# FFN moved from fp32 matmuls to three bf16 parts against sign weights, with DMA transposes and SBUF buffers resized to make room

A Trainium2 kernel in Tile, reviewed for correctness before it was run.

## The reference

~~~python
import numpy as np
import jax
import jax.numpy as jnp
def _softmax(x, axis=-1):
    return jax.nn.softmax(x, axis=axis)
def _gelu(x):
    return jax.nn.gelu(x, approximate=True)
def _silu(x):
    return jax.nn.silu(x)
def _sigmoid(x):
    return jax.nn.sigmoid(x)
def _layernorm(x, axis=-1, eps=1e-05):
    m = jnp.mean(x, axis=axis, keepdims=True)
    v = jnp.var(x, axis=axis, keepdims=True)
    return (x - m) / jnp.sqrt(v + eps)
def _scatter_add(tgt, idx, src, axis=0):
    return tgt.at[idx].add(src)
def _segment_sum(src, seg, n):
    return jax.ops.segment_sum(src, seg, n)
kernel_name = 'mk_seq_postln_d1_jaxref_r2_810fc7'
def setup_inputs(seed: int=0):
    np.random.seed(seed)
    _w = jnp.asarray
    def _L0_attn_setup():
        import jax, jax.numpy as jnp
        import numpy as np
        NUM_HEADS = 16
        key = jax.random.key(seed)
        kx, kq, kk, kv = jax.random.split(key, 4)
        N, S, D = (2, 2048, 512)
        scale = 1.0 / np.sqrt(D)
        x = jax.random.normal(kx, (N, S, D), dtype=jnp.float32)
        Wq = jax.random.normal(kq, (D, D), dtype=jnp.float32) * scale
        Wk = jax.random.normal(kk, (D, D), dtype=jnp.float32) * scale
        Wv = jax.random.normal(kv, (D, D), dtype=jnp.float32) * scale
        return {'x': x, 'Wq': Wq, 'Wk': Wk, 'Wv': Wv}
    _L0_attn_in = _L0_attn_setup()
    def _L0_ffn_setup():
        import jax, jax.numpy as jnp
        import numpy as np
        MAX_VAL = 100.0
        key = jax.random.key(seed)
        k1, k2, k3 = jax.random.split(key, 3)
        B, S, D_IN, D_OUT = (4, 4096, 512, 512)
        x = jax.random.normal(k1, (B, S, D_IN), dtype=jnp.float32)
        weights = jax.random.normal(k2, (D_OUT, D_IN), dtype=jnp.float32)
        scale = jnp.ones((D_OUT,), dtype=jnp.float32)
        bias = jax.random.normal(k3, (D_OUT,), dtype=jnp.float32)
        return {'x': x, 'weights': weights, 'scale': scale, 'bias': bias}
    _L0_ffn_in = _L0_ffn_setup()
    _d = {'L0_attn_x': _L0_attn_in['x'], 'L0_attn_Wq': _L0_attn_in['Wq'], 'L0_attn_Wk': _L0_attn_in['Wk'], 'L0_attn_Wv': _L0_attn_in['Wv'], 'L0_ffn_weights': _L0_ffn_in['weights'], 'L0_ffn_scale': _L0_ffn_in['scale'], 'L0_ffn_bias': _L0_ffn_in['bias']}
    _x0 = _d['L0_attn_x']
    _d['L0_attn_x'] = jax.random.normal(jax.random.fold_in(jax.random.key(seed), 1), (4, 2048, 512), dtype=_x0.dtype)
    del _x0
    return _d
def reference(L0_attn_x, L0_attn_Wq, L0_attn_Wk, L0_attn_Wv, L0_ffn_weights, L0_ffn_scale, L0_ffn_bias):
    def _L0_attn_ref(x, Wq, Wk, Wv):
        import jax, jax.numpy as jnp
        import numpy as np
        NUM_HEADS = 16
        N, S, D = x.shape
        H = NUM_HEADS
        hd = D // H
        q = (x @ Wq.T).reshape(N, S, H, hd).transpose(0, 2, 1, 3)
        k = (x @ Wk.T).reshape(N, S, H, hd).transpose(0, 2, 1, 3)
        v = (x @ Wv.T).reshape(N, S, H, hd).transpose(0, 2, 1, 3)
        energy = jnp.einsum('nhqd,nhkd->nhqk', q, k)
        attn = jax.nn.softmax(energy / jnp.sqrt(jnp.float32(hd)), axis=3)
        out = jnp.einsum('nhql,nhld->nhqd', attn, v)
        return out.transpose(0, 2, 1, 3).reshape(N, S, D)
    def _L0_ffn_ref(x, weights, scale, bias):
        import jax, jax.numpy as jnp
        import numpy as np
        MAX_VAL = 100.0
        w = (weights >= 0.0).astype(x.dtype) * 2.0 - 1.0
        y = jnp.einsum('bsi,oi->bso', x, w)
        y = y * scale + bias
        y = jnp.clip(y, -MAX_VAL, MAX_VAL)
        return y
    x = L0_attn_x
    x = _layernorm(x + _L0_attn_ref(x, L0_attn_Wq, L0_attn_Wk, L0_attn_Wv), axis=-1)
    x = _layernorm(x + _L0_ffn_ref(x, L0_ffn_weights, L0_ffn_scale, L0_ffn_bias), axis=-1)
    return x
_drawn_inputs = setup_inputs
def setup_inputs(seed=0):
    import zlib
    import numpy as np
    out = dict(_drawn_inputs(seed))
    spreads = {'L0_ffn_scale': (1.0, 0.2)}
    factors = {}
    for name, (base, spread) in spreads.items():
        noise = np.random.default_rng([zlib.crc32(name.encode()), seed]).standard_normal(out[name].shape)
        drawn = base * np.exp(spread * noise) if base else spread * noise
        out[name] = jnp.asarray(drawn.astype(out[name].dtype))
    for name, factor in factors.items():
        out[name] = (out[name] * factor).astype(out[name].dtype)
    return out
~~~

## The kernel before

This version passed the check below.

~~~python
import math
from collections import defaultdict
from contextlib import ExitStack
import concourse.bass as bass
import concourse.tile as tile
from concourse import mybir
from concourse.bass import ds, ts
from concourse.masks import make_identity
from concourse._compat import with_exitstack
F32 = mybir.dt.float32
BF16 = mybir.dt.bfloat16
AF = mybir.ActivationFunctionType
ALU = mybir.AluOpType
AX = mybir.AxisListType
PSUM = bass.MemoryType.PSUM
@with_exitstack
def kernel_body(
    ctx: ExitStack,
    tc: tile.TileContext,
    x: bass.AP,
    wq: bass.AP,
    wk: bass.AP,
    wv: bass.AP,
    w_ffn: bass.AP,
    ffn_scale: bass.AP,
    ffn_bias: bass.AP,
    out: bass.AP,
):
    nc = tc.nc
    B, S, D = x.shape
    P = 128
    H = 16
    HD = D // H
    HG = 4
    NG = H // HG
    DC = D // P
    QB = 512
    NQB = S // QB
    NTQ = QB // P
    NT = S // P
    NKB = S // QB
    EPS = 1e-5
    MAX_VAL = 100.0
    SM_SCALE = 1.0 / math.sqrt(HD)
    STEPS = NQB * NT
    THIRDS = (0, 172, 344, D)
    LEAD = NT + 6
    ctx.enter_context(tc.manual_schedule())
    const = ctx.enter_context(tc.tile_pool(name="const", bufs=1))
    xpool = ctx.enter_context(tc.tile_pool(name="xpool", bufs=2))
    stage = ctx.enter_context(tc.tile_pool(name="stage", bufs=4))
    mpool = ctx.enter_context(tc.tile_pool(name="mpool", bufs=2))
    cpool = ctx.enter_context(tc.tile_pool(name="cpool", bufs=2))
    dram = ctx.enter_context(tc.tile_pool(name="dram", bufs=1, space=bass.MemoryType.DRAM))
    xtpool = ctx.enter_context(tc.tile_pool(name="xtpool", bufs=NQB))
    kpool = ctx.enter_context(tc.tile_pool(name="kpool", bufs=2))
    qpool = ctx.enter_context(tc.tile_pool(name="qpool", bufs=3))
    vpool = ctx.enter_context(tc.tile_pool(name="vpool", bufs=2))
    ppool = ctx.enter_context(tc.tile_pool(name="ppool", bufs=4))
    apool = ctx.enter_context(tc.tile_pool(name="apool", bufs=2))
    work = ctx.enter_context(tc.tile_pool(name="work", bufs=2))
    once = ctx.enter_context(tc.tile_pool(name="once", bufs=1))
    small = ctx.enter_context(tc.tile_pool(name="small", bufs=2))
    psum = ctx.enter_context(tc.tile_pool(name="psum", bufs=1, space=PSUM))
    ps = psum.tile([P, 8, QB], F32, name="ps")
    clock = {"PE": 0.0, "ACT": 0.0, "DVE": 0.0}
    free_at = [0.0] * 8
    form = [None]
    def take():
        i = min(range(8), key=lambda k: free_at[k])
        clock["PE"] = max(clock["PE"], free_at[i])
        free_at[i] = math.inf
        return i
    def runs(shape, us):
        clock["PE"] += us + (0.1 if form[0] != shape else 0.0)
        form[0] = shape
    def spend(engine, us, ready=0.0):
        clock[engine] = max(clock[engine], ready) + us
        return clock[engine]
    def give(i, engine, us):
        free_at[i] = spend(engine, us, clock["PE"] + 0.2) + 0.1
    def cols_of(i, a, b):
        return ps[:, i, : a * b].rearrange("p (a b) -> p a b", a=a)
    ident = const.tile([P, P], F32, name="ident")
    make_identity(nc, ident)
    ones_bf = const.tile([P, P], BF16, name="ones_bf")
    nc.vector.memset(ones_bf, 1.0)
    ones = const.tile([P, HD], F32, name="ones")
    nc.vector.memset(ones, 1.0)
    power = const.tile([P, NTQ], F32, name="power")
    nc.vector.memset(power, -0.5)
    eps_t = const.tile([P, 1], F32, name="eps_t")
    nc.vector.memset(eps_t, EPS)
    split = [const.tile([P, NTQ, HG, HD], BF16, name=f"split{i}") for i in range(2)]
    for t in split:
        nc.gpsimd.memset(t, 0.0)
    def load_weight(w, name):
        if name == "ws":
            raw = xpool.tile([P, DC, D], F32, tag="xg", name="raw_ws")
        else:
            raw = ppool.tile([P, DC, D], F32, tag="p", name=f"raw_{name}")
        rows = w.rearrange("(c p) i -> p c i", p=P)
        for cols in [slice(0, D)] if name in ("wv", "ws") else [ts(ic, P) for ic in range(DC)]:
            nc.scalar.dma_start(out=raw[:, :, cols], in_=rows[:, :, cols])
        return raw
    wT = {}
    def transpose_weight(name, ic):
        if ic == 0:
            wT[name] = const.tile([P, DC, D], F32, name=f"{name}T")
        i = take()
        pt = cols_of(i, DC, P)
        for oc in range(DC):
            nc.tensor.transpose(pt[:, oc, :], raws[name][:, oc, ts(ic, P)], ident)
        runs("full", 0.44)
        nc.scalar.copy(wT[name][:, ic, :].rearrange("p (c o) -> p c o", c=DC), pt)
        give(i, "ACT", 0.6)
    def sign_weights():
        ws = raws["ws"]
        nc.gpsimd.tensor_scalar(ws, ws, 0.0, 2.0, ALU.is_ge, ALU.mult)
        for oc in range(DC):
            nc.gpsimd.tensor_scalar(
                ws[:, oc, :], ws[:, oc, :], 1.0, scale_t[:, oc : oc + 1], ALU.subtract, ALU.mult
            )
    raws = {n: load_weight(w, n) for n, w in (("wk", wk), ("wq", wq))}
    scale_t = const.tile([P, DC], F32, name="scale_t")
    bias_bc = const.tile([P, D], F32, name="bias_bc")
    def load_rest():
        for n, w in (("wv", wv), ("ws", w_ffn)):
            raws[n] = load_weight(w, n)
        nc.sync.dma_start(out=scale_t, in_=ffn_scale.rearrange("(c p) -> p c", p=P))
        nc.sync.dma_start(out=bias_bc, in_=ffn_bias.partition_broadcast(P))
    xT = {}
    xin = {}
    res = {}
    xg = {}
    xc = {}
    kT = {}
    qT = {}
    vv = {}
    negm = {}
    parts = {}
    acc = {}
    last_p = {}
    outs = {}
    rec = {}
    sums_of = {}
    coming = [(b, g, j) for b in range(B) for g in range(NQB) for j in range(NTQ)]
    def load_x():
        if coming:
            b, g, j = coming.pop(0)
            xin[b, g, j] = stage.tile([P, D], F32, tag="xs", name="xs")
            nc.sync.dma_start(out=xin[b, g, j], in_=x[b, ds(g * QB + j * P, P), :])
    def transpose_x(b, g, j):
        if j == 0:
            xT[b, g] = xtpool.tile([P, DC, QB], F32, tag="xT", name=f"xT_{b}_{g}")
        xs = xin.pop((b, g, j))
        i = take()
        pt = cols_of(i, DC, P)
        for c in range(DC):
            nc.tensor.transpose(pt[:, c, :], xs[:, ts(c, P)], ident)
        runs("full", 0.44)
        nc.scalar.copy(xT[b, g][:, :, ts(j, P)], pt)
        give(i, "ACT", 0.6)
        load_x()
    def piece(lhs, rhs, dst):
        i = take()
        pp = ps[:, i, :P]
        for c in range(DC):
            nc.tensor.matmul(
                pp, lhsT=lhs(c), rhs=rhs(c), start=(c == 0), stop=(c == DC - 1)
            )
        runs("full", 0.89)
        nc.scalar.copy(dst, pp)
        give(i, "ACT", 0.27)
    def tokens(n, t):
        return lambda c: xT[n // NG, t // NTQ][:, c, ts(t % NTQ, P)]
    def weights(name, n):
        return lambda c: wT[name][:, c, ts(n % NG, P)]
    def project_k(n, t):
        if n not in kT:
            kT[n] = kpool.tile([P, S], F32, tag="kT", name="kT")
        piece(weights("wk", n), tokens(n, t), kT[n][:, ts(t, P)])
    def project_q(n, t):
        qb, j = divmod(t, NTQ)
        if (n, qb) not in qT:
            qT[n, qb] = qpool.tile([P, QB], F32, tag="qT", name="qT")
        piece(weights("wq", n), tokens(n, t), qT[n, qb][:, ts(j, P)])
    def project_v(n, t):
        if n not in vv:
            vv[n] = vpool.tile([P, NT, P], F32, tag="vv", name="vv")
        piece(tokens(n, t), weights("wv", n), vv[n][:, t, :])
    def max_unit(n, qb, u, between):
        qc, kb = divmod(u, NKB)
        if u == 0:
            parts[n, qb] = small.tile([P, NTQ, HG, NKB], F32, tag="part", name="part")
        part = parts[n, qb]
        if n == qb == 0:
            kb, qc = divmod(u, NTQ)
        banks = [take() for _ in range(HG)]
        for h in range(HG):
            rows = slice(h * HD, (h + 1) * HD)
            nc.tensor.matmul(
                ps[:, banks[h], :], lhsT=qT[n, qb][rows, ts(qc, P)],
                rhs=kT[n][rows, ts(kb, QB)], start=True, stop=True,
            )
        runs("rows", 0.86)
        def row_max(h, src):
            nc.vector.tensor_reduce(
                part[:, qc, h : h + 1, kb], src, AX.X, ALU.max, negate=True
            )
        for h in range(HG - 1):
            row_max(h, ps[:, banks[h], :])
            give(banks[h], "DVE", 0.6)
            if h == 0 and between is not None:
                max_parts(*between, banks[h])
                give(banks[h], "DVE", 1.25)
        moved = mpool.tile([P, QB], F32, tag="moved", name="moved")
        nc.scalar.copy(moved, ps[:, banks[-1], :])
        give(banks[-1], "ACT", 0.6)
        def later():
            row_max(HG - 1, moved)
            spend("DVE", 0.6, clock["ACT"])
        return later
    def max_parts(n, qb, i):
        part = parts.pop((n, qb))
        nm = cols_of(i, NTQ, HG)
        sp = split[qb % 2]
        nc.vector.tensor_reduce(nm, part, AX.X, ALU.min)
        nc.vector.tensor_copy(sp[:, :, :, 0], nm)
        nc.vector.tensor_tensor(nm, nm, sp[:, :, :, 0], ALU.subtract)
        nc.vector.tensor_copy(sp[:, :, :, 1], nm)
        nc.vector.tensor_tensor(sp[:, :, :, 2], nm, sp[:, :, :, 1], ALU.subtract)
        negm[n, qb] = small.tile([P, QB], BF16, tag="negm", name="negm")
        nc.sync.dma_start_transpose(
            out=negm[n, qb].rearrange("p (t q) -> p t q", t=NTQ),
            in_=sp.rearrange("p t h d -> p (t h d)"),
        )
    def is_last(n, qb):
        return n == B * NG - 1 and qb == NQB - 1
    def scores(n, qb, kc):
        banks = [take() for _ in range(HG)]
        for h in range(HG):
            rows = slice(h * HD, (h + 1) * HD)
            nc.tensor.matmul(
                ps[:, banks[h], :], lhsT=ones_bf[rows, :], rhs=negm[n, qb][rows, :],
                start=True, stop=False,
            )
        for h in range(HG):
            rows = slice(h * HD, (h + 1) * HD)
            nc.tensor.matmul(
                ps[:, banks[h], :], lhsT=kT[n][rows, ts(kc, P)], rhs=qT[n, qb][rows, :],
                start=False, stop=True,
            )
        runs("rows", 1.08)
        p = ppool.tile([P, HG, QB], F32, tag="p", name="p")
        for h in range(HG):
            nc.scalar.activation(p[:, h, :], ps[:, banks[h], :], AF.Exp, scale=SM_SCALE)
            give(banks[h], "ACT", 0.49)
        return p
    def weighted(pair):
        b = take()
        pb = ps[:, b, :]
        for i, (n, qb, kc, p) in enumerate(pair):
            for h in range(HG):
                cols = slice(h * HD, (h + 1) * HD)
                nc.tensor.matmul(
                    pb[cols, :], lhsT=vv[n][:, kc, cols], rhs=p[:, h, :],
                    start=(i == 0), stop=(i == 1),
                )
        runs("cols", 1.75)
        n, qb, kc, _ = pair[0]
        if is_last(n, qb) and kc >= NT // 2:
            last_sums(pair)
        if kc == 0:
            outs[n, qb] = once.tile([P, QB], F32, tag="oT", name="oT", bufs=2)
            nc.vector.tensor_copy(outs[n, qb], pb)
        else:
            nc.vector.tensor_tensor(outs[n, qb], pb, outs[n, qb], ALU.add)
        give(b, "DVE", 0.6)
    def add_up(n, qb, kc, p, before):
        if kc == 1:
            acc[n, qb] = apool.tile([P, HG, QB], F32, tag="acc", name="acc")
        if 0 < kc < (NT // 2 if is_last(n, qb) else NT - 1):
            a = acc[n, qb]
            nc.gpsimd.tensor_tensor(a, before if kc == 1 else a, p, ALU.add)
        if kc == NT - 1:
            last_p[n, qb] = p
    def ones_times(b, p, start, stop):
        for h in range(HG):
            nc.tensor.matmul(
                ps[h * HD : (h + 1) * HD, b, :], lhsT=ones, rhs=p[:, h, :],
                start=start, stop=stop,
            )
        runs("cols", 0.86)
    sums = []
    def last_sums(pair):
        for n, qb, kc, p in pair:
            if kc == NT // 2:
                sums.append(take())
            ones_times(sums[0], p, kc == NT // 2, kc == NT - 1)
            if kc == NT - 3:
                ones_times(sums[0], acc.pop((n, qb)), False, False)
    def denominators(n, qb):
        if is_last(n, qb):
            b = sums[0]
        else:
            b = take()
            ones_times(b, last_p.pop((n, qb)), True, False)
            ones_times(b, acc.pop((n, qb)), False, True)
        dT = once.tile([P, QB], F32, tag="dT", name="dT")
        nc.scalar.copy(dT, ps[:, b, :])
        give(b, "ACT", 0.6)
        acc[n, qb] = dT
        if not is_last(n, qb):
            columns_of_sums(n, qb)
            at(step[0] + 2, reciprocals, n, qb)
    def turn_back(src):
        i = take()
        pt = cols_of(i, NTQ, P)
        for t in range(NTQ):
            nc.tensor.transpose(pt[:, t, :], src[:, ts(t, P)], ident)
        runs("full", 0.44)
        return i, pt.rearrange("p t (h r) -> p t h r", h=HG)
    def columns_of_sums(n, qb):
        dT = acc.pop((n, qb))
        rows = dram.tile([HG, QB], F32, tag="sums", name="sums", bufs=2)
        nc.sync.dma_start(out=rows, in_=dT.rearrange("(h r) q -> h r q", h=HG)[:, 0, :])
        sums_of[n, qb] = small.tile([P, HG * NTQ], F32, tag="sums", name="sums")
        with nc.allow_non_contiguous_dma(reason="2048 single sums"):
            nc.sync.dma_start(
                out=sums_of[n, qb], in_=rows.rearrange("h (t p) -> p (h t)", p=P)
            )
    def reciprocals(n, qb):
        rec[n, qb] = small.tile([P, NTQ, HG, 1], F32, tag="rec", name="rec")
        if is_last(n, qb):
            i, pd = turn_back(acc.pop((n, qb)))
            nc.vector.reciprocal(rec[n, qb], pd[:, :, :, 0:1])
            give(i, "DVE", 0.3)
        else:
            by_head = sums_of.pop((n, qb)).rearrange("p (h t) -> p t h", h=HG)
            nc.vector.reciprocal(rec[n, qb][:, :, :, 0], by_head)
    def load_columns(n, qb):
        b, g = divmod(n, NG)
        if n == B * NG - 1:
            return
        xc[n, qb] = cpool.tile([P, NTQ, P], F32, tag="xc", name="xc")
        nc.sync.dma_start(
            out=xc[n, qb],
            in_=x[b, ds(qb * QB, QB), ts(g, P)].rearrange("(j p) d -> p j d", p=P),
        )
    def add_attention(n, qb):
        b, g = divmod(n, NG)
        i, pt = turn_back(outs.pop((n, qb)))
        by = rec.pop((n, qb)).to_broadcast([P, NTQ, HG, HD])
        nc.vector.tensor_tensor(pt, pt, by, ALU.mult)
        last = n == B * NG - 1
        cols = xg[b, qb][:, :, ts(g, P)] if last else xc.pop((n, qb))
        heads = cols.rearrange("p t (h r) -> p t h r", h=HG)
        nc.vector.tensor_tensor(heads, pt, heads, ALU.add)
        give(i, "DVE", 1.25)
        if last:
            return
        if g == 0:
            res[b, qb] = dram.tile([QB, D], F32, tag=f"res{qb}", name=f"res_{b}_{qb}", bufs=2)
        nc.sync.dma_start(
            out=res[b, qb][:, ts(g, P)].rearrange("(j p) d -> p j d", p=P), in_=cols
        )
    class Finish:
        def __init__(self, b, g):
            self.b, self.g = b, g
            self.mv, self.rs, self.nb, self.nT, self.rows_rs = {}, {}, {}, {}, {}
        def load_last(self):
            rows = ds(self.g * QB, QB)
            t = xtpool.tile([P, NTQ, D], F32, tag="xT", name="xg_last")
            done = slice(0, (NG - 1) * P)
            nc.sync.dma_start(
                out=t[:, :, done],
                in_=res.pop((self.b, self.g))[:, done].rearrange("(j p) d -> p j d", p=P),
            )
            nc.sync.dma_start(
                out=t[:, :, done.stop :],
                in_=x[self.b, rows, done.stop :].rearrange("(j p) d -> p j d", p=P),
            )
            xg[self.b, self.g] = t
        def load(self):
            xg[self.b, self.g] = xpool.tile([P, NTQ, D], F32, tag="xg", name="xg")
            nc.sync.dma_start(
                out=xg[self.b, self.g],
                in_=res.pop((self.b, self.g)).rearrange("(j p) d -> p j d", p=P),
            )
        def row(self, j):
            return xg[self.b, self.g][:, j, :]
        def stats(self, i, j):
            if j == 0:
                self.mv[i] = small.tile([P, NTQ, 2], F32, tag=f"mv{i}", name="mv")
            st = small.tile([P, 6], F32, tag="st", name="st")
            nc.vector.bn_stats(st, self.row(j))
            nc.vector.bn_aggr(self.mv[i][:, j, :], st)
            spend("DVE", 0.85)
        def rstd(self, i, a=0, z=NTQ):
            ve = small.tile([P, z - a], F32, tag=f"ve{z - a}", name="ve")
            nc.scalar.activation(ve, self.mv[i][:, a:z, 1], AF.Identity, bias=eps_t)
            rs = small.tile([P, z - a], F32, tag=f"rs{i}{z - a}", name="rs", bufs=4 // (z - a) + 1)
            nc.gpsimd.tensor_tensor(rs, ve, power[:, a:z], ALU.pow)
            for j in range(a, z):
                self.rs[i, j] = rs[:, j - a : j - a + 1]
            self.rows_rs[i, a] = rs
        def shift(self, i, a=0, z=NTQ):
            neg = small.tile([P, z - a], F32, tag=f"neg{z - a}", name="neg")
            nc.scalar.activation(neg, self.rows_rs.pop((i, a)), AF.Identity, scale=-1.0)
            nb = small.tile([P, z - a], F32, tag=f"nb{i}{z - a}", name="nb", bufs=4 // (z - a) + 1)
            for j in range(a, z):
                self.nb[i, j] = nb[:, j - a : j - a + 1]
                nc.scalar.activation(
                    self.nb[i, j], self.mv[i][:, j, 0:1], AF.Identity,
                    scale=neg[:, j - a : j - a + 1],
                )
            spend("ACT", 0.25 + 0.2 * (z - a))
        def norm(self, i, j):
            nc.scalar.activation(
                self.row(j), self.row(j), AF.Identity,
                bias=self.nb[i, j], scale=self.rs[i, j],
            )
            spend("ACT", 0.8)
        def turn(self, j):
            i = take()
            pt = cols_of(i, DC, P)
            for c in range(DC):
                nc.tensor.transpose(pt[:, c, :], self.row(j)[:, ts(c, P)], ident)
            runs("full", 0.44)
            self.nT[j] = work.tile([P, DC, P], F32, tag="nT", name="nT", bufs=4)
            nc.scalar.copy(self.nT[j], pt)
            give(i, "ACT", 0.6)
        def ffn(self, j, third):
            cols = slice(0, D) if third is None else slice(THIRDS[third], THIRDS[third + 1])
            i = take()
            py = ps[:, i, : cols.stop - cols.start]
            for c in range(DC):
                nc.tensor.matmul(
                    py, lhsT=self.nT[j][:, c, :], rhs=wT["ws"][:, c, cols],
                    start=(c == 0), stop=(c == DC - 1),
                )
            runs("full", 6.8e-3 * (cols.stop - cols.start))
            nc.vector.tensor_tensor(py, py, bias_bc[:, cols], ALU.add)
            nc.vector.tensor_scalar(py, py, MAX_VAL, -MAX_VAL, ALU.min, ALU.max)
            dst = self.row(j)[:, cols]
            nc.vector.tensor_tensor(dst, dst, py, ALU.add)
            give(i, "DVE", 0.5 + 3.1e-3 * (cols.stop - cols.start))
        def store_tile(self, j):
            nc.sync.dma_start(
                out=out[self.b, ds(self.g * QB + j * P, P), :], in_=self.row(j)
            )
        def store(self):
            nc.sync.dma_start(
                out=out[self.b, ds(self.g * QB, QB), :].rearrange("(j p) d -> p j d", p=P),
                in_=xg.pop((self.b, self.g)),
            )
    N = B * NG
    total = N * STEPS
    ahead = {}
    behind = defaultdict(list)
    tasks = {"col": [], "small": [], "big": []}
    def at(step, f, *args):
        behind[step].append(lambda: f(*args))
    def task(kind, first, last, f, *args, after=None, gap=1):
        tasks[kind].append((last, first, len(tasks[kind]), f, args, after, gap))
        return kind, len(tasks[kind]) - 1
    def finish(b, qb, a, every, w, lag):
        f = Finish(b, qb)
        at(a, f.load)
        for j in range(NTQ):
            at(a + 2 + j, f.stats, 1, j)
        at(a + 6, f.rstd, 1)
        at(a + 7 + lag, f.shift, 1)
        for j in range(NTQ):
            t = a + 8 + lag + every * j
            at(t, f.norm, 1, j)
            turned = task("small", t + 1, t + 3, f.turn, j)
            for k in range(3):
                task("big", t + 2, t + w, f.ffn, j, k, after=turned)
            at(t + w, f.stats, 2, j)
        e = a + 9 + lag + every * (NTQ - 1) + w
        at(e, f.rstd, 2)
        at(e + 1 + lag, f.shift, 2)
        for j in range(NTQ):
            at(e + 2 + lag + j, f.norm, 2, j)
        at(e + 5 + lag, f.store)
    def finish_last(qb, last):
        f = Finish(B - 1, qb)
        at(last - 9, f.load_last)
        a = last + 7
        late = qb == NQB - 2
        for j in range(NTQ):
            at(a + j // 2, f.stats, 1, j)
        at(a + 2, f.rstd, 1)
        at(a + 4, f.shift, 1)
        ffns = []
        for j in range(NTQ):
            t = a + 5 + (j if late else 2 * j)
            by = t + 6
            at(t, f.norm, 1, j)
            if late:
                by = total + (-1, 1, 4, 5)[j]
            turned = task("small", t + 1, t + 3, f.turn, j, after=ffns[j - 2] if j > 1 else None)
            for k in [None] if late else range(3):
                ffn = task("big", by if late else t + 2, by, f.ffn, j, k, after=turned)
            ffns.append(ffn)
            at(by + late, f.stats, 2, j)
        e = total + 7 if late else a + 18
        at(e, f.rstd, 2)
        at(e + 2, f.shift, 2)
        for j in range(NTQ):
            at(e + 3 + j, f.norm, 2, j)
        at(e + 7, f.store)
    def finish_end(qb, last):
        f = Finish(B - 1, qb)
        at(last - 9, f.load_last)
        for j in range(NTQ + 1):
            if j < NTQ:
                at(total + 3, f.stats, 1, j)
                at(total + 3, f.rstd, 1, j, j + 1)
            if j:
                at(total + 3, f.shift, 1, j - 1, j)
                at(total + 3, f.norm, 1, j - 1)
        for j in range(NTQ):
            t = total + (6, 6, 7, 8)[j]
            turned = task("small", t, t, f.turn, j)
            t = total + 7 + j
            task("big", t, t, f.ffn, j, None, after=turned)
            at(t, f.stats, 2, j)
            at(t, f.rstd, 2, j, j + 1)
            at(t + 1, f.shift, 2, j, j + 1)
            at(t + 1, f.norm, 2, j)
            at(t + 1, f.store_tile, j)
    turned = {}
    start = -LEAD - 5
    for ic in range(DC):
        task("small", -10, -2, transpose_weight, "wv", ic)
        task("small", 4, 60, transpose_weight, "ws", ic)
    at(-LEAD - 2, load_rest)
    at(-8, sign_weights)
    for n in range(N):
        b, g = divmod(n, NG)
        s0 = n * STEPS
        ready = [s0 - STEPS + 1] * NQB
        for i in range(NQB):
            if g:
                break
            first = start if n == 0 else s0 - STEPS + (2, 10, 20, 31)[i]
            last = -LEAD + NTQ * i - (2 if i else 6) if n == 0 else first + (12, 12, 11, 8)[i]
            for j in range(NTQ):
                turned[b, i, j] = task("small", first, last, transpose_x, b, i, j)
            ready[i] = first
        for t in range(NT):
            i, j = divmod(t, NTQ)
            free = s0 - STEPS + 1 if n else start
            task("big", max(free, ready[i]), s0 - LEAD - 1 + i * (1 if n else NTQ),
                 project_k, n, t, after=turned[b, i, j])
            last = s0 + NT * i - LEAD + NTQ * j - 1
            if n == 0 and i == 0:
                last = -LEAD - 1 + j
            if g == NG - 1:
                last = min(last, s0 + (0, 9, 19, 30)[i])
            task("big", max(s0 + NT * (i - 2), start), last, project_q, n, t,
                 after=turned[b, i, j])
            last = s0 + t
            if g == NG - 1:
                last = min(last, s0 + (0, 9, 19, 30)[i])
            task("big", max(s0 - STEPS + 2, ready[i], -6), last, project_v, n, t,
                 after=turned[b, i, j])
        for qb in range(NQB):
            first = s0 + NT * qb
            last = first + NT - 1
            ahead[first - 5] = n, qb
            at(last + 2, load_columns, n, qb)
            w = 0 if n == N - 1 else 6
            d = last + 2 if is_last(n, qb) else last + 3
            t = task("col", d, d + w, denominators, n, qb)
            if is_last(n, qb):
                t = task("small", d + 1, d + 1, reciprocals, n, qb, after=t)
                task("small", d + 2, d + 2, add_attention, n, qb, after=t)
            else:
                task("small", d + 3, d + 4 + w, add_attention, n, qb, after=t, gap=3)
            if g == NG - 1:
                if b < B - 1:
                    every = 13 if b < B - 2 else 11
                    finish(b, qb, (b + 1) * NG * STEPS + qb * (5 * every - 1), every, every, 3)
                else:
                    (finish_end if is_last(n, qb) else finish_last)(qb, last)
    def on_vector(t):
        return t[3].__name__ == "ffn"
    def plan(quota=None):
        gone = {kind: set() for kind in tasks}
        done, steps, used = {}, defaultdict(list), defaultdict(int)
        def may(kind, s):
            some = (t for t in tasks[kind] if t[1] <= s and t[2] not in gone[kind])
            return [t for t in some if t[5] is None or done.get(t[5], s) + t[6] <= s]
        s = start
        while any(len(gone[kind]) < len(tasks[kind]) for kind in tasks):
            middle = 0 <= s < total
            soon = s + 2 if 0 <= s + 1 < total else s + 1
            group, at_n = divmod(s, STEPS)
            if not middle:
                most = {"col": 1, "small": 1, "big": 1}
            elif s % 2:
                most = {"small": 1, "big": 2}
            else:
                most = {"col": 1}
            heavy = s in ahead
            for kind in most:
                some = sorted(may(kind, s))
                must = [t for t in some if t[0] < soon]
                can = [t for t in some if t[0] >= soon]
                k = most[kind]
                if kind == "small" and middle and len(some) > 3:
                    k = 2
                if kind == "big" and s < 0 and len(some) > 1 and some[1][0] <= s + 4:
                    k = 2
                if kind == "big" and middle:
                    if quota is not None and not heavy:
                        k = max(1, min(k, -(-quota[group] * (at_n + 1) // STEPS) - used[group]))
                    thirds = [t for t in can if on_vector(t)]
                    can = [t for t in can if not on_vector(t)]
                    if thirds and not can:
                        can = thirds[:1]
                    elif thirds and k == 2 and not heavy and not any(map(on_vector, must)):
                        can = thirds[:1] + can
                picked = must + can[: max(0, k - len(must))]
                for t in sorted(picked, key=lambda t: not on_vector(t)):
                    gone[kind].add(t[2])
                    done[kind, t[2]] = s
                    steps[s].append(t)
                    used[group] += kind == "big"
                    heavy = heavy or t[3] is add_attention
            s += 1
        return steps, used
    for _ in range(4):
        load_x()
    for name in ("wk", "wq"):
        for ic in range(DC):
            transpose_weight(name, ic)
    _, used = plan()
    chosen, _ = plan(used)
    held = []
    before = None
    s = start
    step = [start]
    while s <= max(*chosen, *behind):
        step[0] = s
        now = None
        if 0 <= s < total:
            n, at_n = divmod(s, STEPS)
            qb, kc = divmod(at_n, NT)
            now = (n, qb, kc, scores(n, qb, kc))
        fillers = chosen[s]
        if s < 0:
            for t in fillers:
                t[3](*t[4])
        later = None
        if 0 <= s + LEAD < total:
            n, at_n = divmod(s + LEAD, STEPS)
            later = max_unit(n, *divmod(at_n, NT), ahead.get(s))
        elif s in ahead:
            i = take()
            max_parts(*ahead[s], i)
            give(i, "DVE", 1.25)
        if s == total:
            weighted(held)
            held = []
        if s >= 0:
            for t in fillers:
                t[3](*t[4])
        if s % 2 == 0 and held:
            weighted(held)
            held = []
        if later is not None:
            later()
        if now is not None:
            add_up(*now, before)
            before = now[3]
            held.append(now)
        for f in behind[s]:
            f()
        s += 1
_INS = [
    "L0_attn_x",
    "L0_attn_Wq",
    "L0_attn_Wk",
    "L0_attn_Wv",
    "L0_ffn_weights",
    "L0_ffn_scale",
    "L0_ffn_bias",
]
_OUTS = [((4, 2048, 512), "float32")]
def kernel(**inputs):
    import numpy as _np
    import concourse.bacc as _bacc
    import concourse.tile as _tile
    from concourse import mybir as _mybir
    from concourse.bass_utils import run_bass_kernel_spmd as _run
    nc = _bacc.Bacc("TRN2", target_bir_lowering=False, num_devices=1)
    arrays, args = {}, []
    for name in _INS:
        a = _np.ascontiguousarray(inputs[name])
        arrays[f"in_{name}_dram"] = a
        args.append(nc.dram_tensor(f"in_{name}_dram", a.shape, _mybir.dt.from_np(a.dtype), kind="ExternalInput").ap())
    for i, (shape, dtype) in enumerate(_OUTS):
        dt = _mybir.dt.from_np(_np.dtype(dtype))
        args.append(nc.dram_tensor(f"out_{i}_dram", shape, dt, kind="ExternalOutput").ap())
    with _tile.TileContext(nc) as tc:
        kernel_body(tc, *args)
    r = _run(nc, [arrays], core_ids=[0])
    got = tuple(r.results[0][f"out_{i}_dram"] for i in range(len(_OUTS)))
    return got[0]
~~~

## The change

The FFN weights are only signs, so ±1 is exact in bf16. The normalised row is split into high, middle and low bf16 parts, transposed by DMA and multiplied in twelve bf16 matmuls instead of four slow fp32 ones, with the scale applied afterwards on the Vector engine. The last two query blocks keep the fp32 path through a PE transpose, with scaled fp32 weights. SBUF space comes from a shorter `stage` pool, from reusing the `acc` tile for `dT`, and from idle `kT`, `vv` and `xg` slots that serve as transpose rooms at the end.

~~~diff
--- before.py
+++ after.py
@@ -47,9 +47,9 @@
     LEAD = NT + 6
     ctx.enter_context(tc.manual_schedule())
     const = ctx.enter_context(tc.tile_pool(name="const", bufs=1))
     xpool = ctx.enter_context(tc.tile_pool(name="xpool", bufs=2))
-    stage = ctx.enter_context(tc.tile_pool(name="stage", bufs=4))
+    stage = ctx.enter_context(tc.tile_pool(name="stage", bufs=3))
     mpool = ctx.enter_context(tc.tile_pool(name="mpool", bufs=2))
     cpool = ctx.enter_context(tc.tile_pool(name="cpool", bufs=2))
     dram = ctx.enter_context(tc.tile_pool(name="dram", bufs=1, space=bass.MemoryType.DRAM))
     xtpool = ctx.enter_context(tc.tile_pool(name="xtpool", bufs=NQB))
@@ -57,9 +57,9 @@
     qpool = ctx.enter_context(tc.tile_pool(name="qpool", bufs=3))
     vpool = ctx.enter_context(tc.tile_pool(name="vpool", bufs=2))
     ppool = ctx.enter_context(tc.tile_pool(name="ppool", bufs=4))
     apool = ctx.enter_context(tc.tile_pool(name="apool", bufs=2))
-    work = ctx.enter_context(tc.tile_pool(name="work", bufs=2))
+    work = ctx.enter_context(tc.tile_pool(name="work", bufs=1))
     once = ctx.enter_context(tc.tile_pool(name="once", bufs=1))
     small = ctx.enter_context(tc.tile_pool(name="small", bufs=2))
     psum = ctx.enter_context(tc.tile_pool(name="psum", bufs=1, space=PSUM))
     ps = psum.tile([P, 8, QB], F32, name="ps")
@@ -113,22 +113,24 @@
             nc.tensor.transpose(pt[:, oc, :], raws[name][:, oc, ts(ic, P)], ident)
         runs("full", 0.44)
         nc.scalar.copy(wT[name][:, ic, :].rearrange("p (c o) -> p c o", c=DC), pt)
         give(i, "ACT", 0.6)
-    def sign_weights():
-        ws = raws["ws"]
-        nc.gpsimd.tensor_scalar(ws, ws, 0.0, 2.0, ALU.is_ge, ALU.mult)
-        for oc in range(DC):
-            nc.gpsimd.tensor_scalar(
-                ws[:, oc, :], ws[:, oc, :], 1.0, scale_t[:, oc : oc + 1], ALU.subtract, ALU.mult
-            )
+    def sign_weights(ic, k):
+        w = wT["ws"][:, ic, :]
+        if k == 0:
+            nc.vector.tensor_scalar(w, w, 0.0, 2.0, ALU.is_ge, ALU.mult)
+        elif k == 1:
+            nc.vector.tensor_scalar(ws_bf[:, ic, :], w, 1.0, None, ALU.subtract)
+        else:
+            nc.vector.tensor_tensor(w, ws_bf[:, ic, :], scale_bc, ALU.mult)
     raws = {n: load_weight(w, n) for n, w in (("wk", wk), ("wq", wq))}
-    scale_t = const.tile([P, DC], F32, name="scale_t")
+    ws_bf = const.tile([P, DC, D], BF16, name="ws_bf")
+    scale_bc = const.tile([P, D], F32, name="scale_bc")
     bias_bc = const.tile([P, D], F32, name="bias_bc")
     def load_rest():
         for n, w in (("wv", wv), ("ws", w_ffn)):
             raws[n] = load_weight(w, n)
-        nc.sync.dma_start(out=scale_t, in_=ffn_scale.rearrange("(c p) -> p c", p=P))
+        nc.sync.dma_start(out=scale_bc, in_=ffn_scale.partition_broadcast(P))
         nc.sync.dma_start(out=bias_bc, in_=ffn_bias.partition_broadcast(P))
     xT = {}
     xin = {}
     res = {}
@@ -305,10 +307,14 @@
             b = sums[0]
         else:
             b = take()
             ones_times(b, last_p.pop((n, qb)), True, False)
-            ones_times(b, acc.pop((n, qb)), False, True)
-        dT = once.tile([P, QB], F32, tag="dT", name="dT")
+            whole = acc.pop((n, qb))
+            ones_times(b, whole, False, True)
+        if is_last(n, qb):
+            dT = mpool.tile([P, QB], F32, tag="moved", name="dT")
+        else:
+            dT = whole[:, 0, :]
         nc.scalar.copy(dT, ps[:, b, :])
         give(b, "ACT", 0.6)
         acc[n, qb] = dT
         if not is_last(n, qb):
@@ -368,8 +374,9 @@
     class Finish:
         def __init__(self, b, g):
             self.b, self.g = b, g
             self.mv, self.rs, self.nb, self.nT, self.rows_rs = {}, {}, {}, {}, {}
+            self.parts, self.left, self.room = {}, {}, None
         def load_last(self):
             rows = ds(self.g * QB, QB)
             t = xtpool.tile([P, NTQ, D], F32, tag="xT", name="xg_last")
             done = slice(0, (NG - 1) * P)
@@ -421,27 +428,60 @@
                 self.row(j), self.row(j), AF.Identity,
                 bias=self.nb[i, j], scale=self.rs[i, j],
             )
             spend("ACT", 0.8)
+        def part_high(self, j):
+            self.parts[j] = work.tile([P, 3, D], BF16, tag="parts", name="parts")
+            nc.scalar.copy(self.parts[j][:, 0, :], self.row(j))
+            spend("ACT", 0.6)
+        def less_high(self, j):
+            self.left[j] = work.tile([P, D], F32, tag="left", name="left")
+            nc.vector.tensor_tensor(
+                self.left[j], self.row(j), self.parts[j][:, 0, :], ALU.subtract
+            )
+            spend("DVE", 0.6)
+        def part_middle(self, j):
+            nc.scalar.copy(self.parts[j][:, 1, :], self.left[j])
+            spend("ACT", 0.6)
+        def part_low(self, j):
+            parts = self.parts.pop(j)
+            nc.vector.tensor_tensor(
+                parts[:, 2, :], self.left.pop(j), parts[:, 1, :], ALU.subtract
+            )
+            spend("DVE", 0.6)
+            if self.room is None:
+                self.nT[j] = work.tile([P, 3 * DC, P], BF16, tag="nT", name="nT")
+            else:
+                self.nT[j] = self.room[j]
+            nc.sync.dma_start_transpose(
+                out=self.nT[j], in_=parts.rearrange("p k d -> p (k d)")
+            )
         def turn(self, j):
+            if j == 0:
+                self.room = xpool.tile([P, NTQ, D], F32, tag="xg", name="nT_last")
             i = take()
             pt = cols_of(i, DC, P)
             for c in range(DC):
                 nc.tensor.transpose(pt[:, c, :], self.row(j)[:, ts(c, P)], ident)
             runs("full", 0.44)
-            self.nT[j] = work.tile([P, DC, P], F32, tag="nT", name="nT", bufs=4)
+            self.nT[j] = self.room[:, j, :].rearrange("p (c q) -> p c q", c=DC)
             nc.scalar.copy(self.nT[j], pt)
             give(i, "ACT", 0.6)
         def ffn(self, j, third):
             cols = slice(0, D) if third is None else slice(THIRDS[third], THIRDS[third + 1])
+            w = wT["ws"] if third is None else ws_bf
+            blocks = DC if third is None else 3 * DC
             i = take()
             py = ps[:, i, : cols.stop - cols.start]
-            for c in range(DC):
+            for c in range(blocks):
                 nc.tensor.matmul(
-                    py, lhsT=self.nT[j][:, c, :], rhs=wT["ws"][:, c, cols],
-                    start=(c == 0), stop=(c == DC - 1),
+                    py, lhsT=self.nT[j][:, c, :], rhs=w[:, c % DC, cols],
+                    start=(c == 0), stop=(c == blocks - 1),
                 )
-            runs("full", 6.8e-3 * (cols.stop - cols.start))
+            runs("full", (6.8e-3 if third is None else 5.0e-3) * (cols.stop - cols.start))
+            if third is not None:
+                nc.vector.tensor_tensor(py, py, scale_bc[:, cols], ALU.mult)
+                spend("DVE", 0.35, clock["PE"] + 0.2)
             nc.vector.tensor_tensor(py, py, bias_bc[:, cols], ALU.add)
             nc.vector.tensor_scalar(py, py, MAX_VAL, -MAX_VAL, ALU.min, ALU.max)
             dst = self.row(j)[:, cols]
             nc.vector.tensor_tensor(dst, dst, py, ALU.add)
@@ -464,50 +504,70 @@
         behind[step].append(lambda: f(*args))
     def task(kind, first, last, f, *args, after=None, gap=1):
         tasks[kind].append((last, first, len(tasks[kind]), f, args, after, gap))
         return kind, len(tasks[kind]) - 1
+    def parted(f, t, j):
+        at(t, f.norm, 1, j)
+        at(t, f.part_high, j)
+        at(t + 1, f.less_high, j)
+        at(t + 2, f.part_middle, j)
+        at(t + 3, f.part_low, j)
+        return t + 5
     def finish(b, qb, a, every, w, lag):
         f = Finish(b, qb)
         at(a, f.load)
         for j in range(NTQ):
             at(a + 2 + j, f.stats, 1, j)
         at(a + 6, f.rstd, 1)
         at(a + 7 + lag, f.shift, 1)
         for j in range(NTQ):
-            t = a + 8 + lag + every * j
-            at(t, f.norm, 1, j)
-            turned = task("small", t + 1, t + 3, f.turn, j)
+            t = parted(f, a + 8 + lag + every * j, j)
+            by = t + w - 2
             for k in range(3):
-                task("big", t + 2, t + w, f.ffn, j, k, after=turned)
-            at(t + w, f.stats, 2, j)
-        e = a + 9 + lag + every * (NTQ - 1) + w
+                task("big", t, by, f.ffn, j, k)
+            at(by, f.stats, 2, j)
+        e = by + 1
         at(e, f.rstd, 2)
         at(e + 1 + lag, f.shift, 2)
         for j in range(NTQ):
             at(e + 2 + lag + j, f.norm, 2, j)
         at(e + 5 + lag, f.store)
+    rooms = []
+    def make_rooms():
+        for pool, shape, tag in ((kpool, [P, S], "kT"), (vpool, [P, NT, P], "vv")):
+            t = pool.tile(shape, F32, tag=tag, name="room")
+            t = (t if tag == "kT" else t.rearrange("p t d -> p (t d)")).bitcast(BF16)
+            for i in range(2):
+                rooms.append(
+                    t[:, i * 3 * D : (i + 1) * 3 * D].rearrange("p (k q) -> p k q", q=P)
+                )
     def finish_last(qb, last):
         f = Finish(B - 1, qb)
         at(last - 9, f.load_last)
         a = last + 7
         late = qb == NQB - 2
+        if not late:
+            f.room = rooms
+        if qb == 0:
+            at(a, make_rooms)
         for j in range(NTQ):
             at(a + j // 2, f.stats, 1, j)
         at(a + 2, f.rstd, 1)
         at(a + 4, f.shift, 1)
-        ffns = []
         for j in range(NTQ):
-            t = a + 5 + (j if late else 2 * j)
-            by = t + 6
-            at(t, f.norm, 1, j)
             if late:
+                t = a + 5 + j
+                at(t, f.norm, 1, j)
                 by = total + (-1, 1, 4, 5)[j]
-            turned = task("small", t + 1, t + 3, f.turn, j, after=ffns[j - 2] if j > 1 else None)
-            for k in [None] if late else range(3):
-                ffn = task("big", by if late else t + 2, by, f.ffn, j, k, after=turned)
-            ffns.append(ffn)
+                ready = task("small", t + 1, t + 3, f.turn, j)
+                task("big", by, by, f.ffn, j, None, after=ready)
+            else:
+                t = parted(f, a + 5 + 2 * j, j)
+                by = t + 4
+                for k in range(3):
+                    task("big", t, by, f.ffn, j, k)
             at(by + late, f.stats, 2, j)
-        e = total + 7 if late else a + 18
+        e = total + 7 if late else by + 1
         at(e, f.rstd, 2)
         at(e + 2, f.shift, 2)
         for j in range(NTQ):
             at(e + 3 + j, f.norm, 2, j)
@@ -537,9 +597,11 @@
     for ic in range(DC):
         task("small", -10, -2, transpose_weight, "wv", ic)
         task("small", 4, 60, transpose_weight, "ws", ic)
     at(-LEAD - 2, load_rest)
-    at(-8, sign_weights)
+    for ic in range(DC):
+        for k in range(3):
+            at(80 + 6 * ic + 2 * k, sign_weights, ic, k)
     for n in range(N):
         b, g = divmod(n, NG)
         s0 = n * STEPS
         ready = [s0 - STEPS + 1] * NQB
@@ -583,9 +645,9 @@
                 task("small", d + 3, d + 4 + w, add_attention, n, qb, after=t, gap=3)
             if g == NG - 1:
                 if b < B - 1:
                     every = 13 if b < B - 2 else 11
-                    finish(b, qb, (b + 1) * NG * STEPS + qb * (5 * every - 1), every, every, 3)
+                    finish(b, qb, (b + 1) * NG * STEPS + qb * (5 * every - 1) - 3, every, every, 3)
                 else:
                     (finish_end if is_last(n, qb) else finish_last)(qb, last)
     def on_vector(t):
         return t[3].__name__ == "ffn"
@@ -633,9 +695,9 @@
                     used[group] += kind == "big"
                     heavy = heavy or t[3] is add_attention
             s += 1
         return steps, used
-    for _ in range(4):
+    for _ in range(3):
         load_x()
     for name in ("wk", "wq"):
         for ic in range(DC):
             transpose_weight(name, ic)
~~~

## The check

The check is the build for the chip, then a run in the instruction-level simulator with its race detector on. The run must end, and the outputs must be finite and agree with the reference within bounds. The ways it can end:

A. it passes
B. a data race: two accesses to the same memory (SBUF, PSUM or DRAM) that nothing orders, a PSUM bank conflict among them
C. a semaphore race: a wait that different increments can meet, or an increment or clear that is not ordered with a wait and can change what the wait sees
D. deadlock or hang: instructions wait on each other for ever, whether the build finds the cycle, the simulator stops, or the run times out
E. NaN or inf turns up in an output or on the way
F. wrong values: finite, but they differ from the reference by more than the check allows
G. a read of memory that was never written or still holds another tile's data, or an access out of bounds
H. the build refuses the kernel: no space, an operand or instruction that the hardware rules do not allow, or a check of the builder such as low-precision accumulation
I. the chip stops the program with an error

## The review, before the run

The kernel runs under `tc.manual_schedule()`, so engine streams follow the order in which the Python emits instructions. A slot can be taken again only after every access to its earlier tile. The first question for each tag is therefore whether the old tile's last access is emitted before the new tile's first write.

**`work` pool, now `bufs=1`, in `finish`.** `parted` emits `part_high` at t0, `less_high` at t0+1, `part_middle` at t0+2 and `part_low` at t0+3. Rows are 13 or 11 steps apart, so `parts` and `left` never overlap. The `nT` readers are due by t0+3+w, and the next `nT` write is at t0+every+3, the same step. Fillers run before `behind[s]`, and `must` forces overdue tasks, so this is safe. Successive `Finish` objects are 64 or 54 steps apart. The next `nT` write comes at a+5·every+13, after the last reader at a+4·every+14. Safe.

**`work` pool in `finish_last`, rows not late.** Here `t = parted(f, a + 5 + 2 * j, j)` starts a row every 2 steps, but a `parts` tile lives from t0 to t0+3. For qb 0, `last` is 975 and a is 982.
- Row 0: `part_high` at 987, `part_middle` at 989, `part_low` and its DMA transpose at 990.
- Row 1: `part_high` at 989, which is the first write of a second `parts` tile while the only slot still belongs to row 0.

This is more than a stall. Row 1's `part_high` on ACT waits for row 0's `part_low` on DVE and for the transpose after it. In step 990, `max_unit` still runs, since 990+22 = 1012 < 1024. It emits `nc.scalar.copy(moved, ...)` on ACT behind that `part_high`. `later()` then emits a DVE `row_max` on `moved` ahead of `part_low`, because `behind[s]` comes last in the step.

The cycle is: `part_high(1)` → `part_low(0)` → DVE order → `row_max(moved)` → ACT copy of `moved` → ACT order → `part_high(1)`. No line breaks it. Two `parts` buffers would be needed. `left` just escapes, because row 0's `part_low` precedes row 1's `less_high` within step 990.

**Space.** Per-partition sizes add up to about 211.9 KB. The Trainium skill's SBUF page gives about 208 KiB (212,992 B) usable, so it fits by roughly 1 KB. A second `parts` buffer of 3,072 B would not fit.

**Rooms.** `make_rooms` runs at 982, after the last readers of `kT[14]` and `vv[14]` near 960. Two rooms of 1,536 bf16 fit in the 4,096 of each tile. Query block 0's readers end by 1002, and block 1 writes from 1006. Safe. `nT_last` takes `xg` slots after the last store at 994. Safe.

**`stage` with three buffers.** Three loads are primed, and `transpose_x` runs in the order of `coming`, loading one after each pop. Safe.

**`dT = whole[:, 0, :]`.** The ACT write follows the PE reads of the same tile, a tracked dependency. The next reuse of that `acc` slot is at least eight steps later. Safe. The final block takes a `moved` slot after all max units have ended. Safe.

**Signs.** The transposes of `ws` end by step 60, `sign_weights` runs from 80 to 102, and first use is after 253. Values are {0,2}, then ±1 in bf16, then ±scale along the free dimension. Correct.

**Layout and numerics.** The transpose gives block c = 4k+dc with features on partitions, the same form as the existing `negm` transpose, so `w[:, c % DC, cols]` matches. Three bf16 parts hold about 24 bits, and scale is applied before bias and clip. Fine.

**Builder rules.** The bitcast of the room tiles and the 12-block transpose are new forms, with a small risk.

The least trusted place is the two-step spacing in `finish_last` against the single `parts` slot.

A 8%, B 1%, C 1%, D 80%, E 1%, F 2%, G 2%, H 4%, I 1%.

Forecast: D

## The result

The version deadlocked.

~~~text
DeadlockException: Deadlock detected!
Tile parts_38469 (needed by I-38470, InstTensorCopy from kernel.py::434) is waiting for a slot of tag 'parts' (without tag= or offset=, a tile's tag is its name) of pool 'work' (bufs=1); all of that tag's slots are held by parts_38406.
If the tiles on a line above must be live at the same time, raise bufs= for their tag or give some of them another tag.
  line 772, in kernel: with _tile.TileContext(nc) as tc:
~~~

## The repair

A later version passed the same check. Against the failing version:

~~~diff
--- before.py
+++ after.py
@@ -505,13 +505,13 @@
     def task(kind, first, last, f, *args, after=None, gap=1):
         tasks[kind].append((last, first, len(tasks[kind]), f, args, after, gap))
         return kind, len(tasks[kind]) - 1
-    def parted(f, t, j):
+    def parted(f, t, j, soon=0):
         at(t, f.norm, 1, j)
         at(t, f.part_high, j)
         at(t + 1, f.less_high, j)
-        at(t + 2, f.part_middle, j)
-        at(t + 3, f.part_low, j)
-        return t + 5
+        at(t + 2 - soon, f.part_middle, j)
+        at(t + 3 - soon, f.part_low, j)
+        return t + 5 - soon
     def finish(b, qb, a, every, w, lag):
         f = Finish(b, qb)
         at(a, f.load)
@@ -561,7 +561,7 @@
                 ready = task("small", t + 1, t + 3, f.turn, j)
                 task("big", by, by, f.ffn, j, None, after=ready)
             else:
-                t = parted(f, a + 5 + 2 * j, j)
+                t = parted(f, a + 5 + 3 * j, j, 1)
                 by = t + 4
                 for k in range(3):
                     task("big", t, by, f.ffn, j, k)
~~~

## Which parts matter

Each of these was run through the same check:

- only the part of the repair at lines 508 to 508 (from `def parted(f, t, j):`) of the failing version: deadlocked, as before
- the repair without its part at lines 512 to 514 (from `at(t + 2, f.part_middle, j)`) of the failing version: passed the check
- the repair without its part at lines 564 to 564 (from `t = parted(f, a + 5 + 2 * j, j)`) of the failing version: deadlocked, as before

## Why

**The fault.** The `work` pool has `bufs=1`, so tag `parts` has one slot. In `parted`, a row's `parts` tile is first written by `part_high` at its starting step T. Its last accesses are in `part_low` at T+3: a Vector subtract, then a DMA transpose that reads the tile.

In its branch that is not `late`, `finish_last` starts its rows two steps apart, with `t = parted(f, a + 5 + 2 * j, j)`. The next row's `part_high` therefore falls at T+2, before the previous row's `part_low`.

**Code order, query block 0 of the last group.** Here `last` is 975, `a` is 982 and row 0 starts at 987.

- Step 987: `part_high(0)` takes the slot. This is the holder.
- Step 988: `less_high(0)`.
- Step 989: `part_middle(0)`, then `norm(1)`, then `part_high(1)`. This is the waiter.
- Step 990: `scores`, `max_unit`, `later()`, and only then `part_low(0)` from `behind[s]`.

The waiter thus stands in the code before the holder's last two accesses. `part_high(1)` on the Scalar engine waits for `part_low(0)` and its transpose.

At step 990, 990+22 = 1012 is below 1024, so `max_unit` emits a Scalar copy into `moved`, behind `part_high(1)`. `later()` emits a Vector `row_max` of `moved`, ahead of `part_low(0)`. If each engine keeps code order under `tc.manual_schedule()`, as the review took it and as the result agrees with, the cycle closes.

The message matches. Line 434 of the failing file is `nc.scalar.copy(self.parts[j][:, 0, :], self.row(j))`, the first write of a `parts` tile, and another `parts` tile holds the only slot. Rows in `finish` are 13 or 11 steps apart and do not overlap in this way.

**The repair.** The decisive line is the new call `t = parted(f, a + 5 + 3 * j, j, 1)`. The runs say so: without this part the version deadlocked, and without the part at lines 512 to 514 it passed.

In that second run, spacing is three and the stages keep their old offsets. `part_low(0)` and `part_high(1)` then share step T+3. Row 0 registers its entries first, so `part_low(0)` is emitted first. Every access of the old tile now precedes the first write of the new one, so the wait points backwards in code order and cannot close a cycle. This is a cure, not a silenced check.

The new `soon` parameter on line 508 only lets the call pass a fourth argument. Alone it deadlocked. The lines `at(t + 2 - soon, f.part_middle, j)` to `return t + 5 - soon` are not needed for the pass. They move the last two stages and the matmuls one step earlier, which also puts `part_low(0)` a full step before the next `part_high`.

**Not settled.** The message prints the slot wait but not the other edges, so the path through `moved` comes from the code; other paths may exist. The message does not say which rows its tile numbers belong to. Keeping spacing two with `soon` equal to 1 would also put `part_low(0)` ahead in step T+2; not run. Two `parts` buffers at spacing two: not run.

## On a chip

The build stopped, so no program existed to run on a chip. Had the same waits been emitted, it would most likely hang: the Trainium skill's page "TensorE: Matmul & The Clock Gate" says the Scalar and Vector queues are strict FIFO, and its page "Debugging Trainium Hangs" lists unsatisfiable semaphore waits as a cause of hangs. That is inferred from those pages and the code; nothing shown ran it.

## The review in hindsight

The review was right in letter and place. The deciding step set a tile's lifetime against the row spacing: "Here `t = parted(f, a + 5 + 2 * j, j)` starts a row every 2 steps, but a `parts` tile lives from t0 to t0+3." It then asked whether this was only a stall, and found the edge back through `moved` by noting that `later()` comes before `behind[s]` within a step.

One sentence went too far: "Two `parts` buffers would be needed." It took the two-step spacing as fixed. The run without lines 512 to 514 passed with a single slot, because spacing three puts `part_low` of one row ahead of `part_high` of the next in the same step. The review had already used that ordering to clear `left` in step 990, and the same argument clears the `parts` slot at spacing three.

## What to carry to other kernels

When a hand-scheduled pipeline is split into stages across steps, compare each tile's span from first write to last access with the distance between rows, separately for every caller of the shared helper. Spacing that is safe in one caller can overlap in another. With one slot, check whether every access of the old tile is emitted before the first write of the new one; where one is not, look for a chain of engine order and data dependences that makes it wait on that write. In this kernel, if both fall in the same step's `behind` list, the order of registration decides. Changing the spacing can cure such a deadlock without another buffer.
